# Attention stage: wider probability ring with batched PV work, and expert gate weights and residual rows placed in the Q/K stack memory

A Trainium2 kernel in raw Bass, reviewed for correctness before it was run.

## The reference

~~~python
import numpy as np
import jax
import jax.numpy as jnp
def _softmax(x, axis=-1):
    return jax.nn.softmax(x, axis=axis)
def _gelu(x):
    return jax.nn.gelu(x, approximate=True)
def _silu(x):
    return jax.nn.silu(x)
def _sigmoid(x):
    return jax.nn.sigmoid(x)
def _layernorm(x, axis=-1, eps=1e-05):
    m = jnp.mean(x, axis=axis, keepdims=True)
    v = jnp.var(x, axis=axis, keepdims=True)
    return (x - m) / jnp.sqrt(v + eps)
def _scatter_add(tgt, idx, src, axis=0):
    return tgt.at[idx].add(src)
def _segment_sum(src, seg, n):
    return jax.ops.segment_sum(src, seg, n)
kernel_name = 'mk_prb_d1_jaxref_r8_d7edf2'
def setup_inputs(seed: int=0):
    np.random.seed(seed)
    _w = jnp.asarray
    def _L0_attn_setup():
        import jax, jax.numpy as jnp
        import numpy as np
        B, S, E, H = (2, 256, 256, 16)
        D = E // H
        NEG = -1e+30
        def alibi_slopes(n_heads):
            return jnp.asarray(2.0 ** (-8.0 * np.arange(1, n_heads + 1) / n_heads), dtype=jnp.float32)
        key = jax.random.key(seed)
        ks = jax.random.split(key, 5)
        sc = 0.02
        return {'x': jax.random.normal(ks[0], (B, S, E), dtype=jnp.float32), 'Wq': jax.random.normal(ks[1], (E, E), dtype=jnp.float32) * sc, 'Wk': jax.random.normal(ks[2], (E, E), dtype=jnp.float32) * sc, 'Wv': jax.random.normal(ks[3], (E, E), dtype=jnp.float32) * sc, 'Wo': jax.random.normal(ks[4], (E, E), dtype=jnp.float32) * sc, 'bo': jnp.zeros((E,), dtype=jnp.float32)}
    _L0_attn_in = _L0_attn_setup()
    def _L0_ffn_setup():
        import jax, jax.numpy as jnp
        import numpy as np
        TOP_K = 2
        key = jax.random.key(seed)
        ks = jax.random.split(key, 4)
        G, S, F, E, H = (4, 256, 256, 8, 256)
        return {'x': jax.random.normal(ks[0], (G, S, F), dtype=jnp.float32), 'router_logits': jax.random.normal(ks[1], (F, E), dtype=jnp.float32) * 0.02, 'gating_einsum': jax.random.normal(ks[2], (E, 2, H, F), dtype=jnp.float32) * 0.02, 'linear': jax.random.normal(ks[3], (E, H, F), dtype=jnp.float32) * 0.02, 'per_expert_scale': jnp.ones((E,), dtype=jnp.float32), 'router_scale': jnp.ones((F,), dtype=jnp.float32)}
    _L0_ffn_in = _L0_ffn_setup()
    _d = {'L0_attn_x': _L0_attn_in['x'], 'L0_attn_Wq': _L0_attn_in['Wq'], 'L0_attn_Wk': _L0_attn_in['Wk'], 'L0_attn_Wv': _L0_attn_in['Wv'], 'L0_attn_Wo': _L0_attn_in['Wo'], 'L0_attn_bo': _L0_attn_in['bo'], 'L0_ffn_router_logits': _L0_ffn_in['router_logits'], 'L0_ffn_gating_einsum': _L0_ffn_in['gating_einsum'], 'L0_ffn_linear': _L0_ffn_in['linear'], 'L0_ffn_per_expert_scale': _L0_ffn_in['per_expert_scale'], 'L0_ffn_router_scale': _L0_ffn_in['router_scale']}
    _x0 = _d['L0_attn_x']
    _d['L0_attn_x'] = jax.random.normal(jax.random.fold_in(jax.random.key(seed), 1), (4, 1024, 256), dtype=_x0.dtype)
    del _x0
    return _d
def reference(L0_attn_x, L0_attn_Wq, L0_attn_Wk, L0_attn_Wv, L0_attn_Wo, L0_attn_bo, L0_ffn_router_logits, L0_ffn_gating_einsum, L0_ffn_linear, L0_ffn_per_expert_scale, L0_ffn_router_scale):
    def _L0_attn_ref(x, Wq, Wk, Wv, Wo, bo):
        import jax, jax.numpy as jnp
        import numpy as np
        B, S, E, H = (2, 256, 256, 16)
        D = E // H
        NEG = -1e+30
        def alibi_slopes(n_heads):
            return jnp.asarray(2.0 ** (-8.0 * np.arange(1, n_heads + 1) / n_heads), dtype=jnp.float32)
        b, s, e = x.shape
        q = (x @ Wq).reshape(b, s, H, D).transpose(0, 2, 1, 3)
        k = (x @ Wk).reshape(b, s, H, D).transpose(0, 2, 1, 3)
        v = (x @ Wv).reshape(b, s, H, D).transpose(0, 2, 1, 3)
        scores = jnp.einsum('bhqd,bhkd->bhqk', q, k)
        i = jnp.arange(s)[:, None]
        j = jnp.arange(s)[None, :]
        causal = j <= i
        scores = jnp.where(causal[None, None], scores, NEG)
        bias = alibi_slopes(H)[:, None, None] * (j - i).astype(jnp.float32)
        scores = scores + bias[None]
        scores = scores / jnp.sqrt(jnp.float32(D))
        w = jax.nn.softmax(scores, axis=-1)
        ctx = jnp.einsum('bhqk,bhkd->bqhd', w, v).reshape(b, s, e)
        return ctx @ Wo + bo
    def _L0_ffn_ref(x, router_logits, gating_einsum, linear, per_expert_scale, router_scale):
        import jax, jax.numpy as jnp
        import numpy as np
        TOP_K = 2
        G, S, F = x.shape
        E = router_logits.shape[-1]
        H = linear.shape[1]
        k = TOP_K
        dtype = x.dtype
        var = jnp.mean(jnp.square(x.astype(jnp.float32)), axis=-1, keepdims=True)
        router_input = x * jax.lax.rsqrt(var + 1e-06).astype(dtype)
        root_size = jax.lax.rsqrt(jnp.array(F, dtype=dtype))
        router_input = router_input * root_size * router_scale.astype(dtype)
        logits = jnp.einsum('gsd,de->gse', router_input, router_logits.astype(dtype))
        logits32 = logits.astype(jnp.float32)
        probs = jax.nn.softmax(logits32, axis=-1)
        _, choices = jax.lax.approx_max_k(logits32, k=k)
        indicator = jax.nn.one_hot(choices, E, dtype=probs.dtype).sum(axis=-2)
        renorm = jnp.sum(indicator * probs, axis=-1, keepdims=True)
        renorm = jnp.where(renorm > 0.0, renorm, 1.0)
        weights = probs / renorm
        x_flat = x.reshape((-1, F))
        batch_size = G * S
        choices_flat = choices.ravel()
        xs_order = choices_flat.argsort()
        xs_reverse_argsort = xs_order.argsort()
        xs_indices = jnp.repeat(jnp.arange(batch_size), k)[xs_order]
        sorted_xs = x_flat[xs_indices, :]
        choices_oh = jax.nn.one_hot(choices, num_classes=E, dtype=jnp.int32)
        tokens_per_expert = jnp.sum(choices_oh, axis=(0, 1, 2))
        combine_weights = (choices_oh.astype(jnp.float32) * jnp.expand_dims(weights, axis=2)).sum(axis=-1).astype(weights.dtype)
        w_gate = jnp.transpose(gating_einsum, (0, 3, 1, 2)).reshape(E, F, 2 * H)
        gate_out = jax.lax.ragged_dot(sorted_xs, w_gate.astype(dtype), group_sizes=tokens_per_expert)
        gate_out = gate_out.reshape(gate_out.shape[0], 2, H)
        activation = jax.nn.gelu(gate_out[:, 0, :]) * gate_out[:, 1, :]
        expert_outputs = jax.lax.ragged_dot(activation, linear.astype(dtype), group_sizes=tokens_per_expert)
        expert_indices = jnp.repeat(jnp.arange(E), tokens_per_expert, total_repeat_length=expert_outputs.shape[0])
        expert_outputs = expert_outputs * per_expert_scale.astype(expert_outputs.dtype)[expert_indices, None]
        out = expert_outputs[xs_reverse_argsort].reshape((G, S, k, -1))
        out = jnp.einsum('blkd,blk->bld', out, combine_weights, preferred_element_type=out.dtype)
        return out
    x = L0_attn_x
    xn = _layernorm(x, axis=-1)
    x = x + _L0_attn_ref(xn, L0_attn_Wq, L0_attn_Wk, L0_attn_Wv, L0_attn_Wo, L0_attn_bo) + _L0_ffn_ref(xn, L0_ffn_router_logits, L0_ffn_gating_einsum, L0_ffn_linear, L0_ffn_per_expert_scale, L0_ffn_router_scale)
    return x
_drawn_inputs = setup_inputs
def setup_inputs(seed=0):
    import zlib
    import numpy as np
    out = dict(_drawn_inputs(seed))
    spreads = {'L0_attn_bo': (0.0, 0.1),
     'L0_ffn_per_expert_scale': (1.0, 0.6),
     'L0_ffn_router_scale': (1.0, 0.6)}
    factors = {'L0_attn_Wq': 8.0,
     'L0_attn_Wk': 8.0,
     'L0_attn_Wv': 3.573,
     'L0_attn_Wo': 3.581,
     'L0_ffn_router_logits': 5.078,
     'L0_ffn_gating_einsum': 4.379,
     'L0_ffn_linear': 4.382}
    for name, (base, spread) in spreads.items():
        noise = np.random.default_rng([zlib.crc32(name.encode()), seed]).standard_normal(out[name].shape)
        drawn = base * np.exp(spread * noise) if base else spread * noise
        out[name] = jnp.asarray(drawn.astype(out[name].dtype))
    for name, factor in factors.items():
        out[name] = (out[name] * factor).astype(out[name].dtype)
    return out
~~~

## The kernel before

This version passed the check below.

Parts that the change does not touch are left out, as marked.

~~~python
from contextlib import ExitStack
import concourse.bass as bass
from concourse import mybir
import numpy as np
P = 128
F32 = mybir.dt.float32
BF16 = mybir.dt.bfloat16
I32 = mybir.dt.int32
U32 = mybir.dt.uint32
U16 = mybir.dt.uint16
ALU = mybir.AluOpType
ACT = mybir.ActivationFunctionType
AX_X = mybir.AxisListType.X
ds = bass.ds
B, S, D = 4, 1024, 256
NH, HD = 16, 16
TOK = B * S
NT = TOK // P
DH = D // P
NQ = NH // 4
NE, HID = 8, 256
CH = 512
NC = TOK // CH
NST = 2 * TOK // P + NE
LN_EPS, RMS_EPS = 1e-5, 1e-6
NEG = -1e30
KT = S // P
Q_PART = [0, 1, 2, 0, 1, 0]
K_PART = [0, 0, 0, 1, 1, 2]
R_ALIBI = 6 * HD
R_MAX = R_ALIBI + 6
ROWS = R_MAX + 3
VW = HD + 1
SCALE = float(HD) ** -0.5
UNITS = [
    [(0, 0, 0, 512)],
    [(0, 1, 128, 384), (384, 3, 384, 128)],
    [(0, 2, 256, 256), (256, 6, 768, 256)],
    [(0, 0, 512, 512)],
    [(0, 1, 512, 512)],
    [(0, 2, 512, 512)],
    [(0, 3, 512, 512)],
    [(0, 4, 512, 512)],
    [(0, 5, 640, 384), (384, 7, 896, 128)],
]
NU = len(UNITS)
LOW_LAST, HIGH_FIRST = (2, 0), (2, 1)
DIAG = [[c for c, kt, q0, _ in u if q0 == kt * P] for u in UNITS]
MASKED = [sum(map(len, DIAG[:u])) for u in range(NU + 1)]
def pv_pieces(u):
    unit = UNITS[u]
    if u == LOW_LAST[0]:
        return ([unit[0]], 1), ([unit[1]], 2)
    diagonal = [(c, kt, q0, P) for c, kt, q0, _ in unit if q0 == kt * P]
    if diagonal:
        return ([(c + P, kt, q0 + P, w - P) for c, kt, q0, w in unit if w > P], 0), (diagonal, len(diagonal))
    (c, kt, q0, w), = unit
    return ([(c, kt, q0, w // 2)], 0), ([(c + w // 2, kt, q0 + w // 2, w // 2)], 0)
PV = [pv_pieces(u) for u in range(NU)]
PRING = 3
SRING = 3
PAIRS = 2 * NU
PV_AT = [[] for _ in range(PAIRS)]
for _u in range(NU):
    PV_AT[2 * _u + 1] = [(_u, 0), (_u, 1)]
PV_AT[4], PV_AT[5], PV_AT[7] = [LOW_LAST], [], [HIGH_FIRST, (3, 0), (3, 1)]
ITEMS = []
for _h in range(4):
    ITEMS += [[(_h, 7, 0)], [(_h, 6, 0), (_h, 0, 7 * P)], [(_h, 5, 0), (_h, 1, 6 * P)], [(_h, 4, 0), (_h, 2, 5 * P)]]
    if _h % 2 == 1:
        ITEMS.append([(_h - 1, 3, 0), (_h, 3, 4 * P)])
NI = len(ITEMS) + 1
LEAD = 8
def pair_items():
    first = NI - 1 - LEAD
    out = [[(1, LEAD + p)] for p in range(first)] + [[(2, k)] for k in range(LEAD)]
    out[first + 1].insert(0, (1, NI - 1))
    return out
PAIR_ITEMS = pair_items()
assert len(PAIR_ITEMS) == PAIRS and sum(map(len, PAIR_ITEMS)) == NI
def item_orders():
    seq = [(0, k) for k in range(NI - 1)] + [(1, 0), (0, NI - 1)] + [(1, k) for k in range(1, LEAD)]
    for t in range(B * NQ):
        seq += [(t + j, k) for pair in PAIR_ITEMS for j, k in pair if t + j < B * NQ]
    return {tk: n for n, tk in enumerate(seq)}
ITEM_NO = item_orders()
def head_buffers(nc, ctx):
    sb = lambda name, shape, dt=F32: ctx.enter_context(nc.sbuf_tensor(name, shape, dt))
    sem = lambda name: ctx.enter_context(nc.semaphore(name))
    return {
        "qs": [sb(f"qs{i}", [ROWS, 4, S], BF16) for i in range(NQ)],
        "ks": [sb(f"ks{i}", [ROWS, 4, S], BF16) for i in range(NQ)],
        "vs": [sb(f"vs{i}", [P, KT, 4, VW]) for i in range(NQ)],
        "stack_in": [sem(f"stack_in{i}") for i in range(NQ)],
        "v_in": [sem(f"v_in{i}") for i in range(NQ)],
        "const_in": sem("const_in"),
    }
STACK_DMAS = 2 * len(Q_PART)
def load_quad(sp, scratch, heads, b, hq):
    parts_of = scratch["qk"][hq]
    for r in range(len(Q_PART)):
        for side, dst, part in ((0, heads["qs"][hq], Q_PART[r]), (1, heads["ks"][hq], K_PART[r])):
            src = parts_of[part, 4 * HD * side:4 * HD * (side + 1), ds(S * b, S)]
            sp.dma_start(dst[HD * r:HD * (r + 1), :, :], src.rearrange("(h d) t -> d h t", d=HD)).then_inc(heads["stack_in"][hq], 16)
    sp.dma_start(heads["vs"][hq][:, :, :, :].rearrange("p t h w -> p t (h w)"),
                 scratch["v"][hq][ds(S * b, S), :].rearrange("(t p) w -> p t w", p=P)).then_inc(heads["v_in"][hq], 16)
def project(nc, ins, scratch, keep):
    with ExitStack() as ctx:
        sb = lambda name, shape, dt=F32: ctx.enter_context(nc.sbuf_tensor(name, shape, dt))
        ps = lambda name, shape: ctx.enter_context(nc.psum_tensor(name, shape, F32))
        sem = lambda name: ctx.enter_context(nc.semaphore(name))
        w_qk = sb("w_qk", [P, DH, NQ, P])
        w_vr = sb("w_vr", [P, DH, D + NE])
        rscale = sb("rscale", [P, DH])
        ident, mhalf = keep["ident"], keep["mhalf"]
        x_in = sb("x_in", [P, 2, 4, D])
        xn = sb("xn", [P, 2, 4, D])
        stats = sb("stats", [P, 2, 4, 6])
        mv = sb("mv", [P, 2, 4, 2])
        veps = sb("veps", [P, 2, 4])
        rstd = sb("rstd", [P, 2, 4])
        rsq = sb("rsq", [P, 2, 4])
        xT = sb("xT", [P, 2, DH, CH])
        rest = sb("rest", [P, 2, CH])
        parts = sb("parts", [P, NQ, 3, CH], BF16)
        vt = sb("vt", [P, 2, 4, NQ, 4, VW])
        unused = sb("unused", [P, NST, 2], I32)
        tpsum = ps("tpsum", [P, DH, CH])
        qkpsum = ps("qkpsum", [P, 2, CH])
        vpsum = ps("vpsum", [P, 2, CH])
        weights_in = sem("weights_in")
        unused_set = sem("unused_set")
        const_set = sem("const_set")
        rweight_set = sem("rweight_set")
# ... lines 135 to 157 left out
        RING = 2
        def chunks(eng, body):
# ... lines 160 to 163 left out
            body(NC - 1, 1, False, NC // 2 - 1)
        x_rows = ins["x"].rearrange("(c t p) d -> c p t d", c=NC, p=P)
        xn_rows = scratch["xn"].rearrange("(c t p) d -> c p t d", c=NC, p=P)
        @block.sync
        def _(sp):
            for i in range(2):
                sp.sem_inc(x_stored[i], 16)
                sp.sem_inc(v_stored[i], 16 * NQ)
                if i == 0:
                    sp.dma_start(x_in[:, i], x_rows[i]).then_inc(x_loaded[i], 16)
            for q in range(NQ):
                sp.sem_inc(parts_stored[q], 16)
            sp.dma_start(w_vr[:, :, 0:D], ins["w_v"]).then_inc(weights_in, 16)
            sp.dma_start(w_vr[:, :, D:D + NE], ins["w_r"]).then_inc(weights_in, 16)
            sp.dma_start(rscale[:, :], ins["router_scale"]).then_inc(weights_in, 16)
            sp.dma_start(w_qk[:, :, :, :], ins["w_qk"]).then_inc(weights_in, 16)
            sp.dma_start(x_in[:, 1], x_rows[1]).then_inc(x_loaded[1], 16)
            def stores(c, par, load):
                sp.wait_ge(xn_ready, c + 1)
                sp.dma_start(xn_rows[ds(c, 1)].rearrange("a p t d -> (a p) t d"), xn[:, par]).then_inc(x_stored[par], 16)
                if load:
                    sp.dma_start(x_in[:, par], x_rows[ds(c + 2, 1)].rearrange("a p t d -> (a p) t d")).then_inc(x_loaded[par], 16)
                for q in range(NQ):
                    sp.wait_ge(p3_ready, 4 * c + q + 1 + RING)
# ... lines 188 to 207 left out
        def _(pool):
# ... lines 209 to 216 left out
            STEPS = 3
# ... lines 218 to 335 left out
def route(nc, ins, scratch, keep, heads):
    with ExitStack() as ctx:
        sb = lambda name, shape, dt=F32: ctx.enter_context(nc.sbuf_tensor(name, shape, dt))
        sem = lambda name: ctx.enter_context(nc.semaphore(name))
        counts = ctx.enter_context(nc.psum_tensor("counts", [P, 2, CH], F32))
# ... lines 341 to 357 left out
        tri, ones = sb("tri", [P, P], BF16), sb("ones", [P, P], BF16)
        cnt, run = sb("cnt", [P, NE, NT]), sb("run", [P, NE, NT])
        pos = sb("pos", [P, NE, NT])
        total, total_i = sb("total", [P, NE]), sb("total_i", [P, NE], I32)
        tiles_i, tiles = sb("tiles_i", [P, NE], I32), sb("tiles", [P, NE])
        ends, base = sb("ends", [P, NE]), sb("base", [P, NE])
        slot_f, slot_i = sb("slot_f", [P, NT]), sb("slot_i", [P, 3, NT], I32)
        tile_no, past = sb("tile_no", [1, NST, NE]), sb("past", [1, NST, NE])
        tile_f = sb("tile_f", [1, NST])
# ... lines 367 to 376 left out
        block = ctx.enter_context(nc.Block())
        per_expert = lambda a: a.rearrange("p (t a) -> p t a", a=1).to_broadcast(E3)
        @block.sync
        def _(sp):
            sp.dma_start(escale[:, :], ins["expert_scale"].partition_broadcast(P)).then_inc(scale_in, 16)
            sp.wait_ge(scale_in, 16)
            load_quad(sp, scratch, heads, 0, 0)
            for q in range(NQ):
                sp.dma_start(heads["qs"][q][R_ALIBI:R_MAX, :, :], ins["c_q"][q]).then_inc(heads["const_in"], 16)
                sp.dma_start(heads["ks"][q][R_ALIBI:ROWS, :, :], ins["c_k"]).then_inc(heads["const_in"], 16)
            for hq in range(1, 3):
                load_quad(sp, scratch, heads, 0, hq)
        @block.gpsimd
        def _(pool):
            pool.tensor_scalar(msqe[:, :], keep["msq"][:, :], RMS_EPS, None, ALU.add).then_inc(pool_step, 1)
            pool.wait_ge(pool_step, 1)
            pool.tensor_tensor(rms[:, :], msqe[:, :], keep["mhalf"][:, 0:NT], ALU.pow).then_inc(rms_ready, 1)
            pool.iota(rank_of[:, :], pattern=[[-1, NE]], base=NE, channel_multiplier=0, allow_small_or_imprecise_dtypes=True).then_inc(pool_set, 1)
            pool.iota(tile_no[:, :, :], pattern=[[1, NST], [0, NE]], base=0, channel_multiplier=0, allow_small_or_imprecise_dtypes=True).then_inc(pool_set, 1)
# ... lines 396 to 402 left out
            for k in range(2):
                for c in range(2):
                    pool.iota(keep["entries"][:, k, :, c], pattern=[[P, NT]], base=k * c * TOK, channel_multiplier=1).then_inc(pool_set, 1)
            mask = keep["mask"]
            pool.memset(mask[:, :], 0.0).then_inc(pool_step, 1)
# ... lines 408 to 411 left out
        def _(pe):
            pe.wait_ge(pool_set, 5)
            pe.wait_ge(both_ready, 1)
            rhs = both[:, :, :].rearrange("p t e -> p (t e)")
            pe.matmul(counts[:, 0, 0:NT * NE], tri[:, :], rhs, start=True, stop=True)
            pe.matmul(counts[:, 1, 0:NT * NE], ones[:, :], rhs, start=True, stop=True).then_inc(counted, 1)
        @block.scalar
        def _(act):
# ... lines 420 to 422 left out
        def _(dve):
# ... lines 424 to 466 left out
            dve.wait_ge(pool_set, 4)
            view = lambda j: counts[:, j, 0:NT * NE].rearrange("p (t e) -> p e t", e=NE)
            then(dve.tensor_copy(cnt[:, :, :], view(1)))
            flat = lambda a: a[:, :, :].rearrange("p e t -> p (e t)")
            then(dve.tensor_tensor_scan(flat(run), flat(reset), flat(cnt), 0.0, ALU.mult, ALU.add))
            then(dve.tensor_scalar(total[:, :], run[:, :, NT - 1], float(P - 1), None, ALU.add))
            then(dve.tensor_copy(total_i[:, :], total[:, :]))
            then(dve.tensor_scalar(tiles_i[:, :], total_i[:, :], P.bit_length() - 1, None, ALU.arith_shift_right))
# ... lines 475 to 479 left out
            then(dve.tensor_tensor(pos[:, :, :], pos[:, :, :], view(0), ALU.add))
            then(dve.tensor_tensor(pos[:, :, :], pos[:, :, :], base[:, :].rearrange("p (e a) -> p e a", a=1).to_broadcast([P, NE, NT]), ALU.add))
            for k in range(2):
                then(dve.tensor_tensor(picked[:, :, :], pos[:, :, :].rearrange("p e t -> p t e"), chosen[k][:, :, :], ALU.mult))
# ... lines 484 to 493 left out
def attend(nc, ins, scratch, keep, heads):
    with ExitStack() as ctx:
        sb = lambda name, shape, dt=F32: ctx.enter_context(nc.sbuf_tensor(name, shape, dt))
        sem = lambda name: ctx.enter_context(nc.semaphore(name))
        qs, ks, vs = heads["qs"], heads["ks"], heads["vs"]
        probs = sb("probs", [P, PRING, 4, CH])
        junk = sb("junk", [P, 2, S], BF16)
        maxima = sb("maxima", [P, 2, 4, KT])
        mrest = sb("mrest", [8 * KT, P])
        mparts = sb("mparts", [12 * KT, 2, P], BF16)
        entries = sb("entries_now", [P, 2, 2, 2, 2], I32)
        slots = sb("slots", [P, 2, 2, 2], I32)
        mpsum = ctx.enter_context(nc.psum_tensor("mpsum", [P, 2, S], F32))
        spsum = ctx.enter_context(nc.psum_tensor("spsum", [P, SRING, CH], F32))
        cpsum = ctx.enter_context(nc.psum_tensor("cpsum", [P, CH], F32))
        stack_in, const_in, v_in = heads["stack_in"], heads["const_in"], heads["v_in"]
        mrow_in = [sem(f"mrow_in{i}") for i in range(NQ)]
        cleared = sem("cleared")
        passed = sem("passed3")
        m_ready = sem("m_ready")
        m_taken = sem("m_taken")
        max_step = sem("max_step")
        max_split = sem("max_split")
        s_ready = sem("s_ready")
        exp_done = sem("exp_done")
        masked = sem("masked")
        pv_done = sem("pv_done")
        low_done = sem("low_done")
        ctx_taken = sem("ctx_taken")
        entries_in = [sem(f"entries_in{i}") for i in range(2)]
        entries_out = [sem(f"entries_out{i}") for i in range(2)]
        block = ctx.enter_context(nc.Block())
        RING = 2
        def wait_apart(eng, sem, value):
            eng.wait_ge(sem, value)
            eng.sem_inc(passed, 1)
        def steps(eng, body):
            for t in range(B * NQ):
                body(t, t // NQ, t % NQ, lambda j, t=t: t + j < B * NQ)
        def quad(b, hq, j):
            return b + (hq + j) // NQ, (hq + j) % NQ
        @block.sync
        def _(sp):
            def maxima_rows(n, hq):
                sp.wait_ge(max_split, n + 1)
                sp.dma_start(qs[hq][R_MAX:ROWS, :, :], mparts[:, hq % 2, :]).then_inc(mrow_in[hq], 16)
            def tile_entries(t, par):
                sp.dma_start(entries[:, par], keep["entries"][:, :, ds(2 * t, 2), :]).then_inc(entries_in[par], 16)
                sp.dma_start(slots[:, par], keep["slot"][:, :, ds(2 * t, 2)]).then_inc(entries_in[par], 16)
            for t in range(2):
                tile_entries(t, t)
            maxima_rows(0, 0)
            for e in range(NE):
                sp.dma_start(keep["w_gu"][:, e * DH:(e + 1) * DH], ins["w_gu"][:, e * DH:(e + 1) * DH]).then_inc(keep["w_gu_in"], 16)
            def body(t, b, hq, has):
                par = hq % 2
                if has(3):
                    sp.wait_ge(pv_done, PRING + NU * t)
                    load_quad(sp, scratch, heads, *quad(b, hq, 3))
                if has(1):
                    maxima_rows(t + 1, (hq + 1) % NQ)
                sp.wait_ge(entries_out[par], 64 * (2 * b + hq // 2 + 1))
                if has(2):
                    tile_entries(t + 2, par)
            steps(sp, body)
            for i in range(2):
                sp.wait_ge(entries_out[i], 64 * (B * NQ // 2))
        @block.gpsimd
        def _(pool):
            def body(t, b, hq, has):
                for j in range(1, NU + 1):
                    if j == NU and not has(1):
                        continue
                    mask_unit(NU * t + j, j % NU)
                    if j == LOW_LAST[0]:
                        map_entries(b, hq)
            def map_entries(b, hq):
                par = hq % 2
                wait_apart(pool, entries_in[par], 32 * (2 * b + hq // 2 + 1))
                for i in range(2):
                    for k in range(2):
                        pool.indirect_dma_start(scratch["map"], bass.IndirectOffsetOnAxis(ap=slots[:, par, k, i:i + 1].bitcast(U32), axis=0),
                                                entries[:, par, k, i, :], None).then_inc(entries_out[par], 16)
            def mask_unit(n, u):
                if not DIAG[u]:
                    return
                wait_apart(pool, exp_done, 4 * n + 4 + SRING)
                for c in DIAG[u]:
                    part = probs[:, u % PRING, :, c:c + P]
                    pool.affine_select(out=part, in_=part, compare_op=ALU.is_ge, fill=0.0, base=0,
                                       pattern=[[0, 4], [1, P]], channel_multiplier=-1).then_inc(masked, 1)
            mask_unit(0, 0)
            steps(pool, body)
        @block.vector
        def _(dve):
            dve.sem_inc(m_taken, RING)
            dve.memset(cpsum[:, :], 0.0).then_inc(cleared, 1)
            def item(t, hq, k):
                n = ITEM_NO[t, k]
                slot = n % RING
                dve.wait_ge(m_taken, n + 1)
                wait_apart(dve, m_ready, n + 1)
# ... lines 596 to 618 left out
            for k in range(1, LEAD):
                item(1, 1, k)
            def body(t, b, hq, has):
                for pair in PAIR_ITEMS:
                    for j, k in pair:
                        if has(j):
                            item(t + j, (hq + j) % NQ, k)
            steps(dve, body)
        @block.scalar
        def _(act):
            act.sem_inc(exp_done, SRING)
            def exp(n, u, h):
                m = 4 * n + h
                act.wait_ge(s_ready, m + 1)
                if h == 0:
                    act.wait_ge(pv_done, n + 1)
                act.activation(probs[:, u % PRING, h], spsum[:, (4 * u + h) % SRING], ACT.Exp, scale=SCALE).then_inc(exp_done, 1)
            for h in range(4):
                exp(0, 0, h)
            exp(1, 1, 0)
            def body(t, b, hq, has):
                for j in range(1, NU + 1):
                    u, n = j % NU, NU * t + j
                    if j < NU or has(1):
                        for h in range(1 if j == 1 else 0, 4):
                            exp(n, u, h)
                            if (j, h) == (3, 2):
                                act.wait_ge(low_done, t + 1)
                                act.activation(keep["ctxT"][:, ds(t, 1), 0:CH].rearrange("p a c -> p (a c)"), cpsum[:, :], ACT.Copy).then_inc(ctx_taken, 1)
                if has(1):
                    exp(NU * t + NU + 1, 1, 0)
                act.wait_ge(pv_done, NU * t + NU + PRING)
                act.activation(keep["ctxT"][:, ds(t, 1), CH:S].rearrange("p a c -> p (a c)"), cpsum[:, :], ACT.Copy).then_inc(ctx_taken, 1)
            steps(act, body)
        @block.tensor
        def _(pe):
            pe.sem_inc(pv_done, PRING)
            pe.sem_inc(ctx_taken, 1)
            pe.wait_ge(cleared, 1)
            pe.wait_ge(const_in, 16 * 2 * NQ)
            def item(t, b, hq, k):
# ... lines 660 to 664 left out
                if k < NI - 1:
                    for h, qt, at in ITEMS[k]:
                        w = (qt + 1) * P
                        for c in range(0, w, CH):
                            e = min(w, c + CH)
                            last = pe.matmul(mpsum[:, slot, at + c:at + e], qs[hq][0:R_MAX, h, qt * P:(qt + 1) * P], ks[hq][0:R_MAX, h, c:e],
                                             start=True, stop=True)
                    last.then_inc(m_ready, 1)
# ... lines 673 to 675 left out
            def scores(n, hq, u, h):
                pe.wait_ge(exp_done, 4 * n + h + 1)
                for c, kt, q0, w in UNITS[u]:
                    last = pe.matmul(spsum[:, (4 * u + h) % SRING, c:c + w], ks[hq][:, h, kt * P:(kt + 1) * P], qs[hq][:, h, q0:q0 + w],
                                     start=True, stop=True)
                last.then_inc(s_ready, 1)
            def weighted(t, b, hq, u, half):
                n = NU * t + u
                pieces, needs = PV[u][half]
                if half == 0:
                    pe.wait_ge(exp_done, 4 * n + 4 + SRING)
                if (u, half) == (0, 0):
                    pe.wait_ge(v_in[hq], 16 * (b + 1))
                    pe.wait_ge(ctx_taken, 2 * t + 1)
                if (u, half) == HIGH_FIRST:
                    pe.wait_ge(ctx_taken, 2 * t + 2)
                if needs:
                    pe.wait_ge(masked, MASKED[NU] * t + MASKED[u] + needs)
                for i, (c, kt, q0, w) in enumerate(pieces):
                    for h in range(4):
                        last = pe.matmul(cpsum[32 * h:32 * h + VW, q0 % CH:q0 % CH + w], vs[hq][:, kt, h], probs[:, u % PRING, h, c:c + w],
                                         start=i == 0 and (u, half) in ((0, 0), HIGH_FIRST),
                                         stop=(u, half) == LOW_LAST or kt == KT - 1, tile_position=(0, 32 * h), skip_group_check=True)
                if (u, half) == LOW_LAST:
                    last.then_inc(low_done, 1)
                if half == 1:
                    last.then_inc(pv_done, 1)
            for k in range(NI - 1):
                item(0, 0, 0, k)
            for k in range(LEAD):
# ... lines 706 to 710 left out
                if k >= LEAD - 4:
                    scores(0, 0, 0, k - (LEAD - 4))
            def body(t, b, hq, has):
                for p in range(PAIRS):
                    j = p // 2 + 1
                    u, n = j % NU, NU * t + j
                    b1, hq1 = quad(b, hq, 1) if j == NU else (b, hq)
                    for h in (2 * (p % 2), 2 * (p % 2) + 1):
                        if j < NU or has(1):
                            if u == 0 and h == 0:
                                pe.wait_ge(mrow_in[hq1], 16 * (b1 + 1))
                            scores(n, hq1, u, h)
                        if h % 2 == 0:
                            for ahead, k in PAIR_ITEMS[p]:
                                if has(ahead):
                                    item(t + ahead, *quad(b, hq, ahead), k)
                    for u0, half in PV_AT[p]:
                        weighted(t, b, hq, u0, half)
            steps(pe, body)
def experts(nc, ins, scratch, keep, last_weights):
    RR = 4
    AHEAD = 6
    with ExitStack() as ctx:
        sb = lambda name, shape, dt=F32: ctx.enter_context(nc.sbuf_tensor(name, shape, dt))
        sem = lambda name: ctx.enter_context(nc.semaphore(name))
        w_gu = keep["w_gu"]
        w_down = sb("w_down", [P, NE * DH, D])
        rows = sb("rows", [P, RR, D])
        places = sb("places", [P, NST, 2], I32)
        xT = sb("xTs", [P, 2, DH, P])
        gate = sb("gate", [P, 2, HID])
        hid = sb("hid", [P, 2, HID])
        hT = sb("hT", [P, 2, DH, P])
        y = sb("y", [P, RR, D])
        tp = ctx.enter_context(nc.psum_tensor("tp", [P, 2, CH], F32))
        gu = ctx.enter_context(nc.psum_tensor("gu", [P, 2, CH], F32))
        hp = ctx.enter_context(nc.psum_tensor("hp", [P, 2, CH], F32))
        yp = ctx.enter_context(nc.psum_tensor("yp", [P, 2, CH], F32))
# ... lines 749 to 763 left out
        def _(sp):
            sp.sem_inc(y_free, RR)
            sp.dma_start(places[:, :, :].rearrange("p s c -> p (s c)"), scratch["map"].rearrange("(p s) c -> p (s c)", p=P)).then_inc(places_in, 16)
            for e in range(NE):
                sp.dma_start(w_down[:, e * DH:(e + 1) * DH], ins["w_down"][:, e * DH:(e + 1) * DH]).then_inc(w_in, 16)
            sp.dma_start(last_weights["w_o"][:, :, :], ins["w_o"]).then_inc(last_weights["in"], 16)
            sp.dma_start(last_weights["bias"][:, :], ins["bo"].partition_broadcast(P)).then_inc(last_weights["in"], 16)
            x_rows = ins["x"].rearrange("(g p) d -> p g d", p=P)
            for g in range(0, NT, KT):
                sp.dma_start(last_weights["x"][:, g:g + KT], x_rows[:, g:g + KT, :]).then_inc(last_weights["x_in"], 16)
        @block.gpsimd
        def _(pool):
# ... lines 776 to 799 left out
        def _(act):
# ... lines 801 to 803 left out
            def gelu(s, par):
                act.wait_ge(gu_ready, s + 1)
                act.activation(gate[:, par], gu[:, par, 0:HID], ACT.Gelu_apprx_tanh).then_inc(gate_ready, 1)
            def store(s, m):
                act.wait_ge(yp_ready, s + 1)
# ... lines 809 to 828 left out
        def _(dve):
            def body(s, par, i):
                dve.wait_ge(gate_ready, s + 1)
                dve.tensor_tensor(hid[:, par], gu[:, par, HID:2 * HID], gate[:, par], ALU.mult).then_inc(hid_ready, 1)
                dve.wait_ge(hp_ready, s + 1)
                dve.tensor_copy(hT[:, par].rearrange("p a t -> p (a t)"), hp[:, par, 0:HID]).then_inc(hT_ready, 1)
            tiles(dve, body)
        @block.tensor
        def _(pe):
            pe.wait_ge(keep["w_gu_in"], 16 * NE)
            def rows_T(s, m, i):
                pe.wait_ge(rows_in[m], 16 * (i + 1))
# ... lines 841 to 887 left out
def combine(nc, ins, scratch, keep, last_weights, out):
    with ExitStack() as ctx:
        sb = lambda name, shape, dt=F32: ctx.enter_context(nc.sbuf_tensor(name, shape, dt))
        sem = lambda name: ctx.enter_context(nc.semaphore(name))
        NP = NT // 2
        YR = 4
        LOADS = 3
        w_o, bias, w_in = last_weights["w_o"], last_weights["bias"], last_weights["in"]
        xr, x_in = last_weights["x"], last_weights["x_in"]
        wts = sb("wts", [P, YR, 2, 2])
        inv = sb("inv", [P, 2, NH])
# ... lines 899 to 906 left out
        sumsT = ctx.enter_context(nc.psum_tensor("sumsT", [P, 2, CH], F32))
        backT = ctx.enter_context(nc.psum_tensor("backT", [P, 2, CH], F32))
        proj = ctx.enter_context(nc.psum_tensor("proj", [P, 2, CH], F32))
# ... lines 910 to 917 left out
        out_rows = out.rearrange("(g p) d -> p g d", p=P)
        flat = lambda a: a.rearrange("p t d -> p (t d)")
        @block.sync
        def _(sp):
# ... lines 922 to 937 left out
        def _(pool):
            pool.wait_ge(w_in, 32)
            pool.wait_ge(x_in, 16 * (NT // KT))
            for n in range(NP):
                if n >= 2:
                    pool.wait_ge(acc_ready, n - 1)
                pool.tensor_tensor(xb[:, n % 2], xr[:, 2 * n:2 * n + 2, :], bias[:, :].rearrange("p (a d) -> p a d", a=1).to_broadcast([P, 2, D]), ALU.add).then_inc(xb_ready, 1)
                pool.wait_ge(yw_ready, n + 1)
                if n >= 2:
# ... lines 947 to 949 left out
        def _(pe):
# ... lines 951 to 966 left out
            def project_pair(n):
# ... lines 968 to 970 left out
                for t in range(2):
                    for dh in range(DH):
                        last = pe.matmul(proj[:, n % 2, D * t:D * (t + 1)], ctxnT[:, n % 2, t, P * dh:P * (dh + 1)], w_o[:, dh],
                                         start=dh == 0, stop=dh == DH - 1)
                last.then_inc(proj_ready, 1)
# ... lines 976 to 1004 left out
        def _(dve):
            dve.wait_ge(w_in, 32)
            def normalise(n):
                dve.wait_ge(sumsT_ready, n + 1)
                heads = sumsT[:, :, :].rearrange("p t (h w) -> p t h w", w=32)
                for t in range(2):
                    dve.reciprocal(inv[:, t], heads[:, t, :, HD]).then_inc(inv_ready, 1)
                if n > 0:
                    dve.wait_ge(backT_ready, n)
                dve.wait_ge(inv_ready, 2 * n + 2)
                for t in range(2):
                    last = dve.tensor_tensor(ctxn[:, t], heads[:, t, :, 0:HD],
                                             inv[:, t].rearrange("p (h a) -> p h a", a=1).to_broadcast([P, NH, HD]), ALU.mult)
                last.then_inc(norm_ready, 1)
            def total_up(n):
                dve.wait_ge(proj_ready, n + 1)
                dve.wait_ge(xb_ready, n + 1)
                if n >= 2:
                    dve.wait_ge(pair_done, n - 1)
                dve.tensor_tensor(flat(acc[:, n % 2]), proj[:, n % 2], flat(xb[:, n % 2]), ALU.add).then_inc(acc_ready, 1)
                dve.wait_ge(acc_ready, n + 1)
                dve.wait_ge(y01_ready, n + 1)
                if n >= 2:
                    dve.wait_ge(out_done[n % 2], 16 * (n // 2))
                dve.tensor_tensor(flat(done[:, n % 2]), flat(y01[:, n % 2]), flat(acc[:, n % 2]), ALU.add).then_inc(pair_done, 1)
            normalise(0)
            for n in range(NP):
                if n + 1 < NP:
                    normalise(n + 1)
                if n > 0:
                    total_up(n - 1)
            total_up(NP - 1)
def build(nc, ins, out):
    with ExitStack() as ctx:
        sb = lambda name, shape, dt=F32: ctx.enter_context(nc.sbuf_tensor(name, shape, dt))
        keep = {
            "ident": sb("ident", [P, P]),
            "mhalf": sb("mhalf", [P, NT]),
            "mask": sb("mask", [P, S]),
            "msq": sb("msq", [P, NT]),
            "logits": sb("logits", [P, NT, NE]),
            "weight": sb("weight", [P, 2, NT]),
            "slot": sb("slot", [P, 2, NT], I32),
            "entries": sb("entries", [P, 2, NT, 2], I32),
            "tile_expert": sb("tile_expert", [1, NST], I32),
            "w_gu": sb("w_gu", [P, NE * DH, 2 * HID]),
            "w_gu_in": ctx.enter_context(nc.semaphore("w_gu_in")),
            "ctxT": sb("ctxT", [P, B * NQ, S]),
        }
        scratch = {
            "xn": nc.dram_tensor("xn_rows", [TOK, D], F32).ap(),
            "qk": nc.dram_tensor("qk_parts", [NQ, 3, P, TOK], BF16).ap(),
            "v": nc.dram_tensor("v_rows", [NQ, TOK, 4 * VW], F32).ap(),
            "map": nc.dram_tensor("slot_map", [NST * P, 2], I32).ap(),
            "y": nc.dram_tensor("expert_rows", [2 * TOK + NST * P, D], F32).ap(),
        }
        project(nc, ins, scratch, keep)
        with ExitStack() as held:
            heads = head_buffers(nc, held)
            route(nc, ins, scratch, keep, heads)
            attend(nc, ins, scratch, keep, heads)
        last_weights = {"w_o": sb("w_o", [P, DH, D]), "bias": sb("bias", [P, D]), "x": sb("x_rows", [P, NT, D]),
                        "in": ctx.enter_context(nc.semaphore("wo_in")), "x_in": ctx.enter_context(nc.semaphore("x_rows_in"))}
        experts(nc, ins, scratch, keep, last_weights)
        combine(nc, ins, scratch, keep, last_weights, out)
def bf16_bits(a):
    bits = np.asarray(a, np.float32).view(np.uint32)
    return (bits >> 16).astype(np.uint16)
def constants():
    slopes = (2.0 ** (-8.0 * np.arange(1, NH + 1) / NH)).astype(np.float32)
    parts, rest = [], slopes.copy()
    for _ in range(3):
        top = (rest.view(np.uint32) & np.uint32(0xFFFF0000)).view(np.float32)
        parts.append(top)
        rest = rest - top
    c_q = np.zeros((NQ, 6, 4, S), np.float32)
    for j in range(6):
        c_q[:, j] = parts[j % 3].reshape(NQ, 4, 1)
    pos = np.arange(S)
    c_k = np.ones((9, 4, S), np.float32)
    c_k[0:3] = (pos // 256 * 256)[None, None, :]
    c_k[3:6] = (pos % 256)[None, None, :]
    return bf16_bits(c_q), bf16_bits(c_k)
def kernel(L0_attn_x, L0_attn_Wq, L0_attn_Wk, L0_attn_Wv, L0_attn_Wo, L0_attn_bo, L0_ffn_router_logits,
           L0_ffn_gating_einsum, L0_ffn_linear, L0_ffn_per_expert_scale, L0_ffn_router_scale):
    import concourse.bacc as bacc
    from concourse.bass_utils import run_bass_kernel_spmd
    split = lambda w: np.asarray(w).reshape(DH, P, -1).transpose(1, 0, 2)
    wq, wk = (split(w).reshape(P, DH, NQ, 4 * HD) for w in (L0_attn_Wq, L0_attn_Wk))
    w_gu = np.asarray(L0_ffn_gating_einsum).reshape(NE, 2 * HID, DH, P).transpose(3, 0, 2, 1)
    w_down = np.asarray(L0_ffn_linear).reshape(NE, DH, P, D).transpose(2, 0, 1, 3)
    c_q, c_k = constants()
    arrays = {
        "x": np.asarray(L0_attn_x).reshape(TOK, D),
        "w_qk": np.concatenate([wq, wk], axis=3),
        "w_v": split(L0_attn_Wv),
        "w_r": split(L0_ffn_router_logits),
        "router_scale": np.asarray(L0_ffn_router_scale).reshape(DH, P).T,
        "w_o": split(L0_attn_Wo),
        "bo": np.asarray(L0_attn_bo),
        "w_gu": w_gu.reshape(P, NE * DH, 2 * HID),
        "w_down": w_down.reshape(P, NE * DH, D),
        "expert_scale": np.asarray(L0_ffn_per_expert_scale),
        "c_q": c_q,
# ... lines 1109 to 1111 left out
    nc = bacc.Bacc("TRN2", target_bir_lowering=False, num_devices=1)
    ins = {}
    for name, a in arrays.items():
        ap = nc.dram_tensor(name, a.shape, mybir.dt.from_np(a.dtype), kind="ExternalInput").ap()
        ins[name[3:]] = ap.bitcast(BF16) if a.dtype == np.uint16 else ap
    out = nc.dram_tensor("out", (TOK, D), F32, kind="ExternalOutput").ap()
    build(nc, ins, out)
    r = run_bass_kernel_spmd(nc, [arrays], core_ids=[0])
    return r.results[0]["out"].reshape(B, S, D)
~~~

## The change

The probability ring grows from three slots to four, so that the PV matmuls can be issued in larger batches with longer runs of score matmuls between them. To pay for the extra slot, the Q/K stacks of all four head quads become one SBUF tensor. The expert gate/up weights are a float32 view over quads 0 and 1, and the residual rows `x` are a view over quads 2 and 3. Each half of the gate weights is loaded in the last steps of attention, once the quad beneath it has been read for the last time.

~~~diff
--- before.py
+++ after.py
@@ -56,15 +56,18 @@
         return ([(c + P, kt, q0 + P, w - P) for c, kt, q0, w in unit if w > P], 0), (diagonal, len(diagonal))
     (c, kt, q0, w), = unit
     return ([(c, kt, q0, w // 2)], 0), ([(c + w // 2, kt, q0 + w // 2, w // 2)], 0)
 PV = [pv_pieces(u) for u in range(NU)]
-PRING = 3
+PRING = 4
 SRING = 3
 PAIRS = 2 * NU
 PV_AT = [[] for _ in range(PAIRS)]
-for _u in range(NU):
-    PV_AT[2 * _u + 1] = [(_u, 0), (_u, 1)]
-PV_AT[4], PV_AT[5], PV_AT[7] = [LOW_LAST], [], [HIGH_FIRST, (3, 0), (3, 1)]
+PV_AT[1] = [(0, 0), (0, 1)]
+PV_AT[4] = [(1, 0), (1, 1), LOW_LAST]
+PV_AT[7] = [HIGH_FIRST, (3, 0), (3, 1)]
+PV_AT[11] = [(4, 0), (4, 1), (5, 0), (5, 1)]
+PV_AT[15] = [(6, 0), (6, 1), (7, 0), (7, 1)]
+PV_AT[17] = [(8, 0), (8, 1)]
 ITEMS = []
 for _h in range(4):
     ITEMS += [[(_h, 7, 0)], [(_h, 6, 0), (_h, 0, 7 * P)], [(_h, 5, 0), (_h, 1, 6 * P)], [(_h, 4, 0), (_h, 2, 5 * P)]]
     if _h % 2 == 1:
@@ -83,14 +86,14 @@
     for t in range(B * NQ):
         seq += [(t + j, k) for pair in PAIR_ITEMS for j, k in pair if t + j < B * NQ]
     return {tk: n for n, tk in enumerate(seq)}
 ITEM_NO = item_orders()
-def head_buffers(nc, ctx):
+def head_buffers(nc, ctx, stacks):
     sb = lambda name, shape, dt=F32: ctx.enter_context(nc.sbuf_tensor(name, shape, dt))
     sem = lambda name: ctx.enter_context(nc.semaphore(name))
     return {
-        "qs": [sb(f"qs{i}", [ROWS, 4, S], BF16) for i in range(NQ)],
-        "ks": [sb(f"ks{i}", [ROWS, 4, S], BF16) for i in range(NQ)],
+        "qs": [stacks[0:ROWS, i, 0] for i in range(NQ)],
+        "ks": [stacks[0:ROWS, i, 1] for i in range(NQ)],
         "vs": [sb(f"vs{i}", [P, KT, 4, VW]) for i in range(NQ)],
         "stack_in": [sem(f"stack_in{i}") for i in range(NQ)],
         "v_in": [sem(f"v_in{i}") for i in range(NQ)],
         "const_in": sem("const_in"),
@@ -542,15 +545,17 @@
                 sp.dma_start(slots[:, par], keep["slot"][:, :, ds(2 * t, 2)]).then_inc(entries_in[par], 16)
             for t in range(2):
                 tile_entries(t, t)
             maxima_rows(0, 0)
-            for e in range(NE):
-                sp.dma_start(keep["w_gu"][:, e * DH:(e + 1) * DH], ins["w_gu"][:, e * DH:(e + 1) * DH]).then_inc(keep["w_gu_in"], 16)
             def body(t, b, hq, has):
                 par = hq % 2
                 if has(3):
                     sp.wait_ge(pv_done, PRING + NU * t)
                     load_quad(sp, scratch, heads, *quad(b, hq, 3))
+                elif has(1):
+                    sp.wait_ge(pv_done, PRING + NU * t)
+                    for e in range(NE // 2 * (t % NQ - 1), NE // 2 * (t % NQ)):
+                        sp.dma_start(keep["w_gu"][:, e * DH:(e + 1) * DH], ins["w_gu"][:, e * DH:(e + 1) * DH]).then_inc(keep["w_gu_in"], 16)
                 if has(1):
                     maxima_rows(t + 1, (hq + 1) % NQ)
                 sp.wait_ge(entries_out[par], 64 * (2 * b + hq // 2 + 1))
                 if has(2):
@@ -1046,9 +1051,9 @@
             "weight": sb("weight", [P, 2, NT]),
             "slot": sb("slot", [P, 2, NT], I32),
             "entries": sb("entries", [P, 2, NT, 2], I32),
             "tile_expert": sb("tile_expert", [1, NST], I32),
-            "w_gu": sb("w_gu", [P, NE * DH, 2 * HID]),
+            "stacks": sb("stacks", [P, NQ, 2, 4, S], BF16),
             "w_gu_in": ctx.enter_context(nc.semaphore("w_gu_in")),
             "ctxT": sb("ctxT", [P, B * NQ, S]),
         }
         scratch = {
@@ -1057,14 +1062,16 @@
             "v": nc.dram_tensor("v_rows", [NQ, TOK, 4 * VW], F32).ap(),
             "map": nc.dram_tensor("slot_map", [NST * P, 2], I32).ap(),
             "y": nc.dram_tensor("expert_rows", [2 * TOK + NST * P, D], F32).ap(),
         }
+        words = lambda a: a.rearrange("p i s h t -> p (i s h t)").bitcast(F32)
+        keep["w_gu"] = words(keep["stacks"][:, 0:2]).rearrange("p (e h) -> p e h", h=2 * HID)
         project(nc, ins, scratch, keep)
         with ExitStack() as held:
-            heads = head_buffers(nc, held)
+            heads = head_buffers(nc, held, keep["stacks"])
             route(nc, ins, scratch, keep, heads)
             attend(nc, ins, scratch, keep, heads)
-        last_weights = {"w_o": sb("w_o", [P, DH, D]), "bias": sb("bias", [P, D]), "x": sb("x_rows", [P, NT, D]),
+        last_weights = {"w_o": sb("w_o", [P, DH, D]), "bias": sb("bias", [P, D]), "x": words(keep["stacks"][:, 2:4]).rearrange("p (t d) -> p t d", d=D),
                         "in": ctx.enter_context(nc.semaphore("wo_in")), "x_in": ctx.enter_context(nc.semaphore("x_rows_in"))}
         experts(nc, ins, scratch, keep, last_weights)
         combine(nc, ins, scratch, keep, last_weights, out)
 def bf16_bits(a):
~~~

## The check

The check is the build for the chip, then a run in the instruction-level simulator with its race detector on. The run must end, and the outputs must be finite and agree with the reference within bounds. The ways it can end:

A. it passes
B. a data race: two accesses to the same memory (SBUF, PSUM or DRAM) that nothing orders, a PSUM bank conflict among them
C. a semaphore race: a wait that different increments can meet, or an increment or clear that is not ordered with a wait and can change what the wait sees
D. deadlock or hang: instructions wait on each other for ever, whether the build finds the cycle, the simulator stops, or the run times out
E. NaN or inf turns up in an output or on the way
F. wrong values: finite, but they differ from the reference by more than the check allows
G. a read of memory that was never written or still holds another tile's data, or an access out of bounds
H. the build refuses the kernel: no space, an operand or instruction that the hardware rules do not allow, or a check of the builder such as low-precision accumulation
I. the chip stops the program with an error

## The review, before the run

**Probability ring (least trust).** ACT writes `probs[:, u % PRING, h]`. Pool masks `probs[:, u % PRING, :, c:c + P]`, and PE reads `probs[:, u % PRING, h, c:c + w]`. The slot comes from `u`, the unit within a step, while the guard `act.wait_ge(pv_done, n + 1)` uses the global number `n = NU * t + u`.

The two agree only if `NU` is a multiple of `PRING`. With 9 and 3 they did. With 9 and 4, units 0 to 8 take slots 0,1,2,3,0,1,2,3,0, and the next step's unit 0 takes slot 0 again. Units n-1 and n then share a slot at every step boundary.

First boundary, n=8 then n=9:
- `pe.sem_inc(pv_done, PRING)` starts `pv_done` at 4. `exp(9, 0, 0)` waits for 10, which is six finished units, 0 to 5. Unit 8 is not covered.
- `s_ready` does not help. Scores of unit 9 are issued in pairs 16 and 17, ahead of `PV_AT[17] = [(8, 0), (8, 1)]`.
- Score head 3 of unit 9 waits for `exp_done` ≥ 40. With the initial 3, that means exp 36, head 0 of unit 9, has finished. Head 0 of slot 0 is therefore overwritten before PE issues the PV of unit 8, so its values are wrong on every run.
- Exps 37 to 39 write heads 1 to 3 of slot 0. The PV of unit 8 waits only for `exp_done` ≥ 39, which is exps through 35, and for the masks. These writes and reads are unordered.
- Pool masks both diagonal blocks of unit 8 after `exp_done` ≥ 39. Exp 36 writes the same bytes with no wait on `masked`. ACT against Pool is unordered too.

The later `act.wait_ge(pv_done, NU * t + NU + PRING)` comes after these exps. Other reuses are covered: units 4 to 8 reuse a slot after four units, and units 1 to 3 of the next step after five.

**Deadlock over the new `PV_AT`.** Traced through 18 pairs.
- Score (n,h) needs exps through 4n+h-3, and exp n needs PV through n-4.
- Exp 4 needs PV 0 (pair 1), exp 5 needs PV 1 (pair 4), exps 6 and 7 need PV 2 and 3 (pair 7), and exp 8 needs PV 4 (pair 11).
- `low_done` is raised in pair 4, before ACT waits for it after exp (3,2). `HIGH_FIRST` waits for `ctx_taken` 2t+2, which that copy supplies.
- All 18 halves appear once each, in unit order. No cycle found.

**Gate weights over quads 0 and 1.** The branch runs at t=13 (e 0..3) and t=14 (e 4..7). Each e is 4 KiB and each quad is 16 KiB, so the halves match quads 0 and 1. `sp.wait_ge(pv_done, PRING + NU * t)` means all PV through step t-1 is done, and PE issued that quad's scores earlier. Later `maxima_rows` go to quads 2 and 3. Eight DMAs give 128, matching `16 * NE`. Safe.

**Residual rows over quads 2 and 3.** These are loaded in `experts`, after the attention block ends. This relies on the same block boundary as the other reused SBUF. Safe.

**Space.** `stacks` is 64 KiB and `ctxT` is 64 KiB. `project` adds about 56 KiB, for roughly 190 KiB against about 208 usable (the Trainium skill, "SBUF — State Buffer"). Attention with 32 KiB of `probs` is near 182 KiB. PSUM is unchanged at 4+3+1 banks.

**Views.** 2·2·4·1024 bf16 is 8192 float32, which is 16×512 for `w_gu` and 32×256 for `x`. Offsets are multiples of 4 bytes. The bitcast between element sizes is the only builder risk.

**Accumulation.** The `start` flags stay on (0,0) and `HIGH_FIRST`, and their order is unchanged.

The simulator should report unordered accesses to `probs` slot 0 at the end of the first step, before outputs are compared.

Chances: A 2%, B 85%, C 1%, D 1%, E 1%, F 6%, G 1%, H 3%, I 0%.

Forecast: B.

## The result

The version failed with a data race.

~~~text
RaceCondition: Single-core race (core 0)
WRITE(probs) without proper synchronization with prior op WRITE(probs) which is Pool instruction #100, but this WRITE is only synchronized with Pool instructions through #99.
Prior Instruction I-1560 :  PL TensorScalarAffineSelect out=[dt.float32@probs_set:[[8192, 128], [512, 4], [1, 128]]] in=[R[Pool_zero], dt.float32@probs_set:[[8192, 128], [512, 4], [1, 128]]] base=0 pattern=[[0, 4], [1, 128]] channel_multiplier=-1 compare_op=AluOpType.is_ge fill_value=nan  update:S[masked]++1
Current Instruction I-3702 : ACT Activation wait:S[pv_done]>=10 out=[dt.float32@probs_set:[[8192, 128], [1, 512]]] in=[dt.float32@spsum_set:[[1536, 128], [1, 512]], 0, 0.25, 0] func=ActivationFunctionType.Exp  update:S[exp_done]++1
~~~

## The repair

A later version passed the same check. Against the failing version:

~~~diff
--- before.py
+++ after.py
@@ -578,19 +578,19 @@
                 for i in range(2):
                     for k in range(2):
                         pool.indirect_dma_start(scratch["map"], bass.IndirectOffsetOnAxis(ap=slots[:, par, k, i:i + 1].bitcast(U32), axis=0),
                                                 entries[:, par, k, i, :], None).then_inc(entries_out[par], 16)
             def mask_unit(n, u):
                 if not DIAG[u]:
                     return
                 wait_apart(pool, exp_done, 4 * n + 4 + SRING)
                 for c in DIAG[u]:
-                    part = probs[:, u % PRING, :, c:c + P]
+                    part = probs[:, n % PRING, :, c:c + P]
                     pool.affine_select(out=part, in_=part, compare_op=ALU.is_ge, fill=0.0, base=0,
                                        pattern=[[0, 4], [1, P]], channel_multiplier=-1).then_inc(masked, 1)
             mask_unit(0, 0)
             steps(pool, body)
         @block.vector
         def _(dve):
             dve.sem_inc(m_taken, RING)
             dve.memset(cpsum[:, :], 0.0).then_inc(cleared, 1)
             def item(t, hq, k):
@@ -631,19 +631,19 @@
             steps(dve, body)
         @block.scalar
         def _(act):
             act.sem_inc(exp_done, SRING)
             def exp(n, u, h):
                 m = 4 * n + h
                 act.wait_ge(s_ready, m + 1)
                 if h == 0:
                     act.wait_ge(pv_done, n + 1)
-                act.activation(probs[:, u % PRING, h], spsum[:, (4 * u + h) % SRING], ACT.Exp, scale=SCALE).then_inc(exp_done, 1)
+                act.activation(probs[:, n % PRING, h], spsum[:, (4 * u + h) % SRING], ACT.Exp, scale=SCALE).then_inc(exp_done, 1)
             for h in range(4):
                 exp(0, 0, h)
             exp(1, 1, 0)
             def body(t, b, hq, has):
                 for j in range(1, NU + 1):
                     u, n = j % NU, NU * t + j
                     if j < NU or has(1):
                         for h in range(1 if j == 1 else 0, 4):
                             exp(n, u, h)
@@ -692,19 +692,19 @@
                 if (u, half) == (0, 0):
                     pe.wait_ge(v_in[hq], 16 * (b + 1))
                     pe.wait_ge(ctx_taken, 2 * t + 1)
                 if (u, half) == HIGH_FIRST:
                     pe.wait_ge(ctx_taken, 2 * t + 2)
                 if needs:
                     pe.wait_ge(masked, MASKED[NU] * t + MASKED[u] + needs)
                 for i, (c, kt, q0, w) in enumerate(pieces):
                     for h in range(4):
-                        last = pe.matmul(cpsum[32 * h:32 * h + VW, q0 % CH:q0 % CH + w], vs[hq][:, kt, h], probs[:, u % PRING, h, c:c + w],
+                        last = pe.matmul(cpsum[32 * h:32 * h + VW, q0 % CH:q0 % CH + w], vs[hq][:, kt, h], probs[:, n % PRING, h, c:c + w],
                                          start=i == 0 and (u, half) in ((0, 0), HIGH_FIRST),
                                          stop=(u, half) == LOW_LAST or kt == KT - 1, tile_position=(0, 32 * h), skip_group_check=True)
                 if (u, half) == LOW_LAST:
                     last.then_inc(low_done, 1)
                 if half == 1:
                     last.then_inc(pv_done, 1)
             for k in range(NI - 1):
                 item(0, 0, 0, k)
             for k in range(LEAD):
~~~

## Which parts matter

Each of these was run through the same check:

- only the part of the repair at lines 587 to 587 (from `part = probs[:, u % PRING, :, c:c + P]`) of the failing version: failed with a data race, as before
- only the part of the repair at lines 640 to 640 (from `act.activation(probs[:, u % PRING, h], spsum[:, (4 * u + h) % SRING], `) of the failing version: failed with a data race ("RaceCondition: Single-core race (core 0) / READ(probs) without proper synchronization with prior op WRITE(probs) which is Pool instruction #100, but this READ is only synchronized with Pool instructions through #99. / Prior Instruction I-1560 :  PL TensorScalarAffineSelect out=[dt.float32@probs_set:[[8192, 128], [512, 4], [1, 128]]] in=[R[Pool_zero], dt.float32@probs_set:[[8192, 128], [512, 4], [1, 128]]] base=0 pattern=[[0, 4], [1, 128]] channel_multiplier=-1 compare_op=AluOpType.is_ge fill_value=nan  update:S[masked]++1")
- only the part of the repair at lines 701 to 701 (from `last = pe.matmul(cpsum[32 * h:32 * h + VW, q0 % CH:q0 % CH + w], vs[hq`) of the failing version: failed with a data race, as before
- the repair without its part at lines 587 to 587 (from `part = probs[:, u % PRING, :, c:c + P]`) of the failing version: failed with a data race ("RaceCondition: Single-core race (core 0) / READ(probs) without proper synchronization with prior op WRITE(probs) which is Pool instruction #100, but this READ is only synchronized with Pool instructions through #99. / Prior Instruction I-1560 :  PL TensorScalarAffineSelect out=[dt.float32@probs_set:[[8192, 128], [512, 4], [1, 128]]] in=[R[Pool_zero], dt.float32@probs_set:[[8192, 128], [512, 4], [1, 128]]] base=0 pattern=[[0, 4], [1, 128]] channel_multiplier=-1 compare_op=AluOpType.is_ge fill_value=nan  update:S[masked]++1")
- the repair without its part at lines 640 to 640 (from `act.activation(probs[:, u % PRING, h], spsum[:, (4 * u + h) % SRING], `) of the failing version: failed with a data race, as before
- the repair without its part at lines 701 to 701 (from `last = pe.matmul(cpsum[32 * h:32 * h + VW, q0 % CH:q0 % CH + w], vs[hq`) of the failing version: failed with a data race ("RaceCondition: Single-core race (core 0) / READ(probs) without proper synchronization with prior op WRITE(probs) which is Activation instruction #194, but this READ is only synchronized with Activation instructions through #192. / Prior Instruction I-3816 : ACT Activation wait:S[pv_done]>=22 out=[dt.float32@probs_set+2048:[[8192, 128], [1, 512]]] in=[dt.float32@spsum_set:[[1536, 128], [1, 512]], 0, 0.25, 0] func=ActivationFunctionType.Exp  update:S[exp_done]++1")

## Why

**The fault.** The slot index and the wait count different things. The failing version selects the slot with `u % PRING` in three places: the mask, the exp and the PV matmul. The guard in `exp`, `act.wait_ge(pv_done, n + 1)`, uses the global unit number `n = NU * t + u`. They agree in every step only where `NU` is a multiple of `PRING`. `NU` is 9, so `PRING = 3` worked. With `PRING = 4`, unit 8 uses slot 0, and so does unit 0 of the next step.

**The message.**
- `wait:S[pv_done]>=10` gives n = 9, head 0: exp 36, counting from 0. Its output starts at `probs` offset 0, which is slot 0, head 0.
- `pv_done` starts at `PRING` = 4, so 10 covers the PV of units 0 to 5.
- `s_ready` ≥ 37 adds that PE has passed `PV_AT[15]`, so unit 7's mask is covered.
- Nothing covers unit 8. Its PV is in `PV_AT[17]`, after the scores of unit 9.
- The prior op writes four heads by 128 columns at offset 0. In slot 0, only units 0 and 8 have a diagonal block at column 0, and unit 0's mask is ordered through its PV. So the prior op is the first mask of unit 8. That mask waits for `exp_done` ≥ 39, and nothing makes exp 36 wait for it.

**The effect.** Score head 3 of unit 9 waits for `exp_done` ≥ 40, so exp 36 has finished before PE reaches the PV of unit 8. Head 0 of that unit is already overwritten.

**The repair.** All three places now use `n % PRING`. The earlier owner of the slot is unit n−4, and `pv_done` ≥ n+1 means that units 0 to n−4 are finished. A masked unit's PV also waits for `masked`, so the mask is ordered too. This is a cure and not a silenced check.

**The parts.** No line is enough alone, and none can be left out.
- With line 640 unrepaired, exp 36 still lands in slot 0, and the race is as before.
- With 640 but not 587, the exps move to slot 1 while `mask_unit(9, 0)` still edits slot 0. The reported READ conflicts with the same Pool instruction #100. The reader is not printed. The best fit is the in-place read of mask 9: its wait on unit 9's exps orders it after unit 7's mask only, while the PV of unit 8 does wait for its masks.
- Without 701, PE reads slots by `u`. The prior write waits for `pv_done` ≥ 22, so it is unit 21 head 0, exp 84, at offset 2048, which is slot 1. The PV of unit 19 (`u` = 1) reads slot 1. By then PE has waited for score (21, 1), `exp_done` ≥ 86, which is exps through 82. The gap from exp 82 to exp 84 matches #192 to #194. That form would also read wrong slots, starting at unit 9, in every step whose number `t` is not a multiple of 4; no run shows those values.

**Not involved.** The shared stacks, the `w_gu` and `x` views, the split gate-weight loads, `PV_AT` and `SRING` stay as they were in the version that passed. `spsum` keeps `(4 * u + h) % SRING`, which is sound because 36 scores per step is a multiple of 3.

**Not settled.** `PRING = 4` with the old `PV_AT` was not run. By the arithmetic it has the same clash, since unit 8 was in pair 17 there too. How the tool numbers the `passed` increments on Pool is not shown.

## On a chip

Yes, by the code: PE cannot reach the PV of unit 8 until exp 36 has overwritten head 0 of its slot, so attention would be wrong at each of the 15 step boundaries, and nothing in the code would report it. The remaining heads and the mask would depend on timing. No chip run is shown.

## The review in hindsight

The review was right, and named the pair of accesses that the tool reported: "Exp 36 writes the same bytes with no wait on `masked`. ACT against Pool is unordered too." The deciding step was to set the slot index in `u` against the wait in `n`, ask whether `NU` is a multiple of `PRING`, and then count the first boundary in numbers.

One step could say more. It says of exps 37 to 39 that the PV of unit 8 "waits only for `exp_done` ≥ 39". That is true of that PV's own wait, and the review had just shown that PE passes a wait for 40 first. The conclusion stands, because 40 covers exps through 36 and leaves 37 to 39 unordered.

Its clearance of the stack views, the gate-weight loads, the space and the `PV_AT` order is borne out by the repaired version, which kept them all and passed.

## What to carry to other kernels

When a ring's depth changes, check that the slot index and the wait count the same running number. An index that restarts every outer step agrees with a wait on the running number in every step only if the units per step are a multiple of the depth, so work out the first step boundary in numbers. Change every user of the ring together: here producer, in-place editor and consumer each had to be repaired, and leaving out any one raced again.
